# A change to a kernel

A Trainium2 kernel in raw Bass. Each change is traced through the code before it is run; then its result is given, and at the end why.

## The inputs

From the reference program:

~~~python
kernel_name = 'mk_decoder_preln_d2_seqx_r8_96b17c'
~~~

The reference program's inputs, by name, type and shape:

~~~text
x: float32 [4, 512, 128]
ctx_1024: float32 [4, 32, 128]
mask_1xSxS2_ff0: float32 [1, 512, 32]
mask_BxS2_bf0: bool [4, 32]
L0_attn_W_in: float32 [128, 4096]
L0_attn_b_in: float32 [4096]
L0_attn_W_out: float32 [1024, 128]
L0_attn_b_out: float32 [128]
L0_xattn_kernel_q: float32 [1, 1, 128, 128]
L0_xattn_kernel_k: float32 [1, 1, 128, 128]
L0_xattn_kernel_v: float32 [1, 1, 128, 128]
L0_xattn_bias_q: float32 [128]
L0_xattn_bias_k: float32 [128]
L0_xattn_bias_v: float32 [128]
L0_ffn_q_w: float32 [128, 128]
L0_ffn_q_b: float32 [128]
L0_ffn_k_w: float32 [128, 64]
L0_ffn_k_b: float32 [64]
L0_ffn_v_w: float32 [128, 64]
L0_ffn_v_b: float32 [64]
L0_ffn_o_w: float32 [128, 128]
L0_ffn_o_b: float32 [128]
L0_ffn_router_w: float32 [128, 8]
L0_ffn_router_b: float32 [8]
L0_ffn_w1: float32 [8, 128, 256]
L0_ffn_b1: float32 [8, 256]
L0_ffn_w2: float32 [8, 256, 128]
L0_ffn_b2: float32 [8, 128]
L1_attn_wq: float32 [128, 1024]
L1_attn_wk: float32 [128, 1024]
L1_attn_wv: float32 [128, 1024]
L1_attn_wo: float32 [1024, 128]
L1_attn_q_norm_w: float32 [1024]
L1_attn_k_norm_w: float32 [1024]
L1_xattn_Wq: float32 [128, 128]
L1_xattn_bq: float32 [128]
L1_xattn_Wkv: float32 [128, 256]
L1_xattn_bkv: float32 [256]
L1_xattn_Wout: float32 [128, 128]
L1_xattn_bout: float32 [128]
L1_ffn_w_gate: float32 [352, 128]
L1_ffn_w_up: float32 [352, 128]
L1_ffn_w_down: float32 [128, 352]
~~~

## The kernel

This version passes the check below. Parts that the changes do not touch are left out, as marked.

~~~python
from contextlib import ExitStack
import numpy as np
import concourse.bass as bass
from concourse import mybir
P = 128
B = 4
S = 512
QT = S // P
CK = 32
BANK = 512
BANKS = 8
H0, E0 = 16, 64
# ... lines 13 to 21 left out
TILES1 = [(0, 128, 0, 0), (128, 112, 112, 1), (240, 112, 224, 1), (352, 112, 336, 1), (464, 48, 384, 2)]
HX, DX = 16, 8
FI = 352
FCH = [(0, 128), (128, 128), (256, 96)]
BLK = 16
ALU = mybir.AluOpType
ACT = mybir.ActivationFunctionType
AX = mybir.AxisListType
# ... lines 30 to 67 left out
    at, places = 0, {}
# ... lines 69 to 73 left out
    jobs = [(("tb", i), 1, [("bias_cols", i + 1)]) for i in range(2)]
# ... lines 75 to 110 left out
    jobs = [(("tb", 2), 1, [("expand_cols", 1)])]
# ... lines 112 to 151 left out
def stage_d_jobs():
    jobs = [(("gt", i), 1, [("gram_turned", i + 1)]) for i in range(4)]
# ... lines 154 to 157 left out
    steps = B * len(TILES1)
    def start(n):
        b, ti = divmod(n, len(TILES1))
        out = []
        if ti == 0:
            for h in range(HD1):
                out += [(("dQ", b, h), 1, [("d_q", HD1 * b + h + 1)]), (("dK", b, h), 1, [("d_k", HD1 * b + h + 1)])]
            if b + 1 < B:
                out += [(("yt", b + 1, m), 1, [("xqk", 2 * (b + 1) + m + 1)]) for m in range(2)]
        return out + [(("dS", n), 2, [("d_biased", n + 1)]), (("dV", n), 2, [("d_v", n + 1)])]
    def finish(n):
        out = [(("dY", n), 2, [("d_y", n + 1)])]
        b, ti = divmod(n, len(TILES1))
        return out + ([(("out1", b), 1, [("x_new", 3 * B + b + 1)])] if ti == len(TILES1) - 1 else [])
    jobs += start(0) + start(1)
    for n in range(steps):
        if n + 2 < steps:
# ... lines 175 to 209 stand in the diff
    fulls, user, placed = [0] * BANKS, [[]] * BANKS, {}
    for key, size, read in jobs:
        pos += -pos % size
# ... lines 213 to 219 left out
        placed[key] = (k, size, fulls[k], waits)
        pos += size
    return placed
def decoder_kernel(nc, a, out, stop=6):
    places, n_consts = constant_places()
    placed = place_jobs(psum_jobs())
    with ExitStack() as ctx:
        def sb(name, shape, dt=F32):
            return ctx.enter_context(nc.sbuf_tensor(name, shape, dt))
        sems = {}
        def sem(name):
            if name not in sems:
                sems[name] = ctx.enter_context(nc.semaphore(name))
            return sems[name]
        PS = ctx.enter_context(nc.psum_tensor("PS", [P, BANKS, BANK], F32))
        full_sem = [ctx.enter_context(nc.semaphore(f"bank_full{k}")) for k in range(BANKS)]
        def bank(key):
            k, size = placed[key][:2]
            return PS[:, k, :] if size == 1 else PS[:, k:k + size, :]
        def full(eng, key):
            k, _, value, _ = placed[key]
            eng.wait_ge(full_sem[k], value)
# ... lines 242 to 245 left out
        ident = const("ident")
        identb = sb("identb", [P, P], BF16)
        X = sb("X", [P, B, QT, P])
        Y = sb("Y", [P, B, QT, P])
# ... lines 250 to 287 left out
        def carve(at, shape, dt=F32):
            n = int(np.prod(shape))
            words = n if dt == F32 else n // 2
            t = ARENA[:, at:at + words]
            if dt != F32:
                t = t.bitcast(dt)
            if len(shape) > 1:
                names = "abcd"[:len(shape)]
                t = t.rearrange(f"p ({' '.join(names)}) -> p {' '.join(names)}",
                                **{c: s for c, s in zip(names, shape)})
            return t, at + words
        HT, at = carve(0, [2, PAIRS, S])
        D, at = carve(at, [2, 2, QT, S])
        MQ, at = carve(at, [2, S])
        SK, at = carve(at, [2, S])
        KSQ, at = carve(at, [S])
        VA, at = carve(at, [3, QT, P])
        GA, at = carve(at, [3, S])
        LR, at = carve(at, [S])
        RR, at = carve(at, [S])
        GR, at = carve(at, [S])
        K2, at = carve(at, [2, QT, 2])
        WPAIR, at = carve(at, [2, S])
        WSUM, at = carve(at, [2, 2, S])
# ... lines 312 to 318 left out
        WX, at = carve(0, [2, GROUPS, P])
        VC, at = carve(at, [2, QT, HC, 32])
        V32, at = carve(at, [2, S])
        HI, at = carve(at, [2, S], BF16)
        R1, at = carve(at, [2, S])
        MID, at = carve(at, [2, S], BF16)
        KST, at = carve(at, [S], BF16)
        QS, at = carve(at, [2, S], BF16)
        KM, at = carve(at, [2, 4, S], BF16)
        NMX, at = carve(at, [2, QT, 4])
        RMX, at = carve(at, [QT, 4])
        TMX, at = carve(at, [2, QT, P], BF16)
        AOS, at = carve(at, [2, S])
        RCP, at = carve(at, [QT, 4])
        AOTOK, at = carve(at, [2, QT, HC * KPH])
        AOT, at = carve(at, [S])
        PT_SLOTS = 12
        PT, end = carve(at, [PT_SLOTS, 2, S])
        CT, at = carve(at, [B, S])
        ACC, at = carve(at, [2, S])
        TMP, at = carve(at, [2, S])
        H1, at = carve(at, [2, 2, S])
# ... lines 341 to 348 left out
        WQT, at = carve(at, [3, 3 * P])
        W_SCRATCH = []
        for shape in ([4, 32], [FI], [FI], [FI]):
            t, at = carve(at, shape)
            W_SCRATCH.append(t)
        FW, at = {}, 26700
# ... lines 355 to 362 left out
        WGU = flat_kvg[:, 2304:2304 + 2 * FI].rearrange("p (i n) -> p i n", i=2)
        WD = Wout[:, 0:3, :]
        QT1, at = carve(0, [HD1, S])
        KT1, at = carve(at, [HD1, S])
        V1, at = carve(at, [4, HD1 * P])
        SM, at = carve(at, [3, HD1, P])
        PT1, at = carve(at, [2, HD1, P])
        YT1, at = carve(at, [HD1, S])
        XQK, at = carve(at, [2, 2, S])
        YM, at = carve(at, [2, QT, P])
        NM1, at = carve(at, [3, HD1])
        SUM1, at = carve(at, [3, HD1])
        RC1, at = carve(at, [3, HD1])
        SS, at = carve(at, [B, 2, QT])
        RL, at = carve(at, [B, 2, QT])
        RMS, at = carve(at, [B, 2, QT])
        BM, at = carve(at, [3, HD1, P])
# ... lines 380 to 382 left out
        EW = {}
        at = 0
# ... lines 385 to 387 left out
        MK8 = sb("MK8", [P, B * CK], U8)
        MB = sb("MB", [P, B, CK])
        KTX, at = carve(0, [B, CK])
        CT4, at = carve(at, [B, 4 * CK])
        V4, at = carve(at, [2, P])
        VX, at = carve(at, [B, 4, P])
# ... lines 394 to 415 stand in the diff
                     "mask_bias", "f_weights_in", "f_wq", "f_w", "f_yq", "f_x", "f_silu", "f_h", "f_hq", "f_ht", "x_final"):
            sem(name)
# ... lines 418 to 428 left out
        def tensor_c(pe, begin, done):
# ... lines 430 to 438 left out
                    pe.wait_ge(sem("xt_ready"), 2 * B + b + 1)
# ... lines 440 to 473 left out
            def values(w):
                b, g = divmod(w, GROUPS)
                pe.wait_ge(sem("c_v"), b + 1)
                o = begin(("cV4", w))
                for kt in range(QT):
                    for j in range(4):
                        n = 8 * w + 4 * (kt // 2) + j
                        pe.wait_ge(sem("c_exp"), n + 1)
                        mm = pe.matmul(o[32 * j:32 * j + 32, :], VC[:, b % 2, kt, 4 * g + j, :],
                                       PT[:, n % PT_SLOTS, kt % 2, :], start=kt == 0, stop=kt == QT - 1)
                done(mm, ("cV4", w))
# ... lines 485 to 566 left out
        def scalar_c(act):
# ... lines 568 to 579 left out
            def out_copy(w):
                full(act, ("cV4", w))
                if w >= 2:
                    full(act, ("cA", w - 2))
                act.copy(AOS[:, w % 2], bank(("cV4", w))).then_inc(sem("c_aos"), 1)
# ... lines 585 to 626 left out
        def vector_c(dve, link):
# ... lines 628 to 745 left out
            for i in range(B * NE):
# ... lines 747 to 755 left out
                        dve.wait_ge(sem("x_new"), 2 * B + b - 1)
# ... lines 757 to 760 left out
                dve.tensor_tensor(TMP[:, i % 2].rearrange("p (t d) -> p t d", t=QT),
                                  bank(("h2", i)).rearrange("p (t d) -> p t d", t=QT),
                                  CMB[:, b * QT:(b + 1) * QT, e].unsqueeze(2).to_broadcast([P, QT, P]),
                                  ALU.mult).then_inc(sem("weighed"), 1)
                if e == NE - 1:
                    dve.wait_ge(sem("summed"), i + 1)
                    dve.wait_ge(sem("xy"), b + 1)
                    dve.scalar_tensor_tensor(out=X[:, b], in0=ACC[:, b % 2].rearrange("p (t d) -> p t d", t=QT),
                                             scalar=0.3, in1=X[:, b], op0=ALU.mult, op1=ALU.add).then_inc(sem("x_new"), 1)
        def pool_c(pool):
            for b in range(B):
                pool.wait_ge(sem("ln_y"), 2 * B + b + 1)
                pool.tensor_tensor(X[:, b], X[:, b], Y[:, b], ALU.add).then_inc(sem("xy"), 1)
            for i in range(B * NE):
                b = i // NE
                pool.wait_ge(sem("weighed"), i + 1)
                pool.wait_ge(sem("acc_set"), b + 1)
                if i:
# ... lines 779 to 784 stand in the diff
            for i in range(4):
                m, half = divmod(i, 2)
                o = begin(("gt", i))
                if i == 0:
                    pe.wait_ge(sem("x_new"), 3 * B)
# ... lines 790 to 802 left out
            for b in range(B):
                pe.wait_ge(sem("xt_ready"), 3 * B + b + 1)
# ... lines 805 to 860 left out
            for n in range(STEPS1):
                if n + 2 < STEPS1:
# ... lines 863 to 868 stand in the diff
                for h in range(HD1):
                    mm = pe.transpose(o[:, h, 0:nq], SM[0:nq, n % 3, h, :], ident[0:nq, 0:nq])
                done(mm, ("dT", n))
            finish(STEPS1 - 1)
        def scalar_d(act, rstd, xt_out):
# ... lines 874 to 878 left out
            for m in range(2):
                full(act, ("gg", m))
                act.copy(GM[:, m, :], bank(("gg", m))[:, 0:P]).then_inc(sem("gram"), 1)
# ... lines 882 to 892 left out
            def turn_y(b):
                for m in range(2):
                    full(act, ("yt", b, m))
                    act.copy(XQK[:, b % 2, m], bank(("yt", b, m))).then_inc(sem("xqk"), 1)
            def start(n):
                b, ti = divmod(n, len(TILES1))
                if ti == 0:
                    for h in range(HD1):
                        full(act, ("dK", b, h))
                        c = NCOL["L1_attn_k_norm_w"] + h
                        act.activation(KT1[:, h], bank(("dK", b, h)), ACT.Copy, scale=BN[:, c:c + 1]).then_inc(sem("d_k"), 1)
                    if b + 1 < B:
                        turn_y(b + 1)
            def softmax(n):
                nq = TILES1[n % len(TILES1)][1]
                act.wait_ge(sem("d_max"), n + 1)
                for h in range(HD1):
                    act.activation(SM[0:nq, n % 3, h], SM[0:nq, n % 3, h], ACT.Exp, bias=NM1[0:nq, n % 3, h:h + 1],
                                   accum_out=SUM1[0:nq, n % 3, h:h + 1]).then_inc(sem("d_exp"), 1)
            def turned(n):
                nq = TILES1[n % len(TILES1)][1]
                full(act, ("dT", n))
                act.copy(PT1[:, n % 2, :, 0:nq], bank(("dT", n)).rearrange("p k (h c) -> p (k h) c", c=P)[:, :, 0:nq]
                         ).then_inc(sem("d_pt"), 1)
# ... lines 917 to 933 stand in the diff
                    full(dve, ("z", b, m))
                    if b:
                        dve.wait_ge(sem("ss"), b)
                    dve.tensor_tensor(ZY[:, m], Y[:, b], bank(("z", b, m)).rearrange("p (t d) -> p t d", t=QT),
                                      ALU.mult).then_inc(sem("zy"), 1)
                dve.wait_ge(sem("zy"), 2 * b + 2)
                dve.tensor_reduce(SS[:, b], ZY, AX.X, ALU.add).then_inc(sem("ss"), 1)
            def scale_y(b):
                dve.wait_ge(sem("r_rms"), b + 1)
                for m in range(2):
# ... lines 944 to 947 left out
                    dve.tensor_tensor(YM[:, m], Y[:, b], RMS[:, b, m].unsqueeze(2).to_broadcast([P, QT, P]),
                                      ALU.mult).then_inc(sem("ym"), 1)
            def start(n):
# ... lines 951 to 964 left out
                dve.scalar_tensor_tensor(out=SM[0:nq, n % 3].rearrange("p h c -> p (h c)"),
                                         in0=bank(("dS", n))[0:nq].rearrange("p k c -> p (k c)"), scalar=SCALE1,
                                         in1=BM[0:nq, kind].rearrange("p h c -> p (h c)"),
                                         op0=ALU.mult, op1=ALU.add).then_inc(sem("d_biased"), 1)
                dve.wait_ge(sem("d_biased"), n + 1)
                dve.tensor_reduce(NM1[0:nq, n % 3], SM[0:nq, n % 3], AX.X, ALU.max, negate=True).then_inc(sem("d_max"), 1)
# ... lines 971 to 982 left out
            def weights(n):
                nq = TILES1[n % len(TILES1)][1]
                dve.wait_ge(sem("d_exp"), HD1 * (n + 1))
                link(dve.reciprocal(RC1[0:nq, n % 3], SUM1[0:nq, n % 3]))
                dve.tensor_tensor(SM[0:nq, n % 3], SM[0:nq, n % 3],
                                  RC1[0:nq, n % 3].unsqueeze(2).to_broadcast([nq, HD1, P]), ALU.mult).then_inc(sem("d_norm"), 1)
            scale_y(0)
# ... lines 990 to 1000 stand in the diff
        def tensor_e(pe, begin, done, ln_turn):
            pe.wait_ge(sem("e_weights_in"), 16 * 6)
            o = begin(("eK", 0))
            done(pe.matmul(o[:, 0:P], EW["k"], CTXT[:], start=True, stop=True), ("eK", 0))
            pe.wait_ge(sem("e_ctx4"), 1)
# ... lines 1006 to 1017 stand in the diff
                pe.wait_ge(sem("e_kx"), b + 1)
# ... lines 1019 to 1058 stand in the diff
                act.activation(QTX[:, b], bank(("eQ", b)), ACT.Identity, bias=BN[:, c:c + 1]).then_inc(sem("e_q"), 1)
            def turned(n):
                b, t = divmod(n, QT)
# ... lines 1062 to 1079 stand in the diff
            dve.tensor_copy(CT4.rearrange("p b (r j) -> p b r j", r=4),
                            CTXT[:].rearrange("p (b j) -> p b j", b=B).unsqueeze(2).to_broadcast([P, B, 4, CK])
                            ).then_inc(sem("e_ctx4"), 1)
            dve.wait_ge(sem("e_k"), 1)
            for b in range(B):
                dve.tensor_tensor(KX[:, b], KTX[:, b].unsqueeze(1).to_broadcast([P, HX, CK]),
                                  const("xhead").unsqueeze(2).to_broadcast([P, HX, CK]), ALU.mult).then_inc(sem("e_kx"), 1)
            for b in range(B):
                full(dve, ("eV", b))
                if b >= 2:
                    dve.wait_ge(sem("e_vx"), b - 1)
                dve.tensor_tensor(V4[:, b % 2], bank(("eV", b))[:, 0:P], EW["bias_v"], ALU.add).then_inc(sem("e_v4"), 1)
# ... lines 1092 to 1106 stand in the diff
                    dve.wait_ge(sem("e_exp"), n - 2)
                if n >= 2:
                    dve.wait_ge(sem("e_shift"), n - 1)
                dve.scalar_tensor_tensor(out=SE[:, n % 3], in0=bank(("eS", n)).rearrange("p (h j) -> p h j", h=HX),
                                         scalar=SCALEX, in1=MB[:, b].unsqueeze(1).to_broadcast([P, HX, CK]),
                                         op0=ALU.mult, op1=ALU.add).then_inc(sem("e_biased"), 1)
                dve.wait_ge(sem("e_biased"), n + 1)
# ... lines 1114 to 1128 stand in the diff
                pool.wait_ge(sem("ln_y"), 4 * B + b + 1)
                pool.tensor_tensor(X[:, b], X[:, b], EW["bias_out"].unsqueeze(1).to_broadcast([P, QT, P]),
# ... lines 1131 to 1137 stand in the diff
            r = slice(0, rows)
            amax, sc, rc, short = (scratch[0][r, k, 0:blocks] for k in range(4))
            by = lambda t: t[r, 0:n].rearrange("p (k i) -> p k i", i=BLK)
            wide = lambda t: t.unsqueeze(2).to_broadcast([rows, blocks, BLK])
            v = src.rearrange("p (k i) -> p k i", i=BLK)
# ... lines 1143 to 1145 left out
            link(dve.reciprocal(rc, sc))
            link(dve.tensor_scalar(short, rc, 1.0 - 2.0 ** -24, None, ALU.mult))
            link(dve.tensor_tensor(by(scratch[1]), v, wide(short), ALU.mult))
            link(dve.tensor_scalar(M.bitcast(U32), A.bitcast(U32), 0x7F800000, None, ALU.bitwise_and))
            link(dve.tensor_scalar(M, M, 1.0, 3.0 * 2.0 ** 21, ALU.max, ALU.mult))
            link(dve.tensor_tensor(T, A, M, ALU.add))
# ... lines 1152 to 1244 stand in the diff
            for b in range(B):
                sp.dma_start(X[:, b], a["x"][b].rearrange("(t p) d -> p t d", p=P)).then_inc(sem("x_in"), 16)
            w_in = a["L0_attn_W_in"].rearrange("d (h k e) -> d k h e", k=4, e=E0)
            for half in range(2):
                sp.dma_start(WQ[:, :, half, :], w_in[:, 0]).then_inc(sem("win_in"), 16)
            for kind in range(3):
                sp.dma_start(WKVG[:, kind], w_in[:, kind + 1]).then_inc(sem("win_in"), 16)
            b_in = a["L0_attn_b_in"].rearrange("(r e) -> r e", e=E0)
            for half in range(2):
                sp.dma_start(BROW[:, half * 64:half * 64 + 64], b_in).then_inc(sem("rows_in"), 16)
            for name in NCOL:
                src = a[name]
                src = src.rearrange("e (c f) -> (e c) f", f=P) if name == "L0_ffn_b1" else src.rearrange("(r f) -> r f", f=P)
                sp.dma_start(NROW[NCOL[name]:NCOL[name] + src.shape[0], :], src).then_inc(sem("rows_in"), 16)
            sp.dma_start(BV[:], a["L0_attn_b_in"].rearrange("(h k e) -> h k e", k=4, e=E0)[:, 2, :]
                         .partition_broadcast(P)).then_inc(sem("bcast_in"), 16)
            sp.dma_start(Bout[:], a["L0_attn_b_out"].partition_broadcast(P)).then_inc(sem("bcast_in"), 16)
            sp.dma_start(Wout[:], a["L0_attn_W_out"].rearrange("(c p) d -> p c d", p=P)).then_inc(sem("bcast_in"), 16)
            for i, name in enumerate(("kernel_q", "kernel_k", "kernel_v")):
                sp.dma_start(XK[:, i, :], a["L0_xattn_" + name][0, 0]).then_inc(sem("xw_in"), 16)
            sp.dma_start(BXV[:], a["L0_xattn_bias_v"].partition_broadcast(P)).then_inc(sem("xw_in"), 16)
            sp.dma_start(CTX[:], a["ctx_1024"].rearrange("b s d -> (b s) d")).then_inc(sem("xw_in"), 16)
# ... lines 1267 to 1282 left out
            if stop > 3:
                sp.wait_ge(sem("g_sb"), UNITS)
                for t, src in ((WQK1[0], a["L1_attn_wq"]), (WQK1[1], a["L1_attn_wk"]), (WV1, a["L1_attn_wv"]),
                               (WO1, a["L1_attn_wo"].rearrange("(h p) d -> p h d", p=P))):
                    sp.dma_start(t, src).then_inc(sem("d_weights_in"), 16)
                sp.dma_start(MK8[:], a["mask_BxS2_bf0"].rearrange("b s -> (b s)").partition_broadcast(P)
                             ).then_inc(sem("d_weights_in"), 16)
                sp.wait_ge(sem("h_done"), UNITS)
                for name in ("gate", "up"):
                    w = a["L1_ffn_w_" + name]
                    for c, (r0, n) in enumerate(FCH):
                        sp.dma_start(FW[name][0:n, c * P:(c + 1) * P], w[r0:r0 + n, :]).then_inc(sem("f_weights_in"), 16)
                sp.dma_start(FW["down"], a["L1_ffn_w_down"]).then_inc(sem("f_weights_in"), 16)
                sp.wait_ge(sem("weighed"), B * NE)
                sp.wait_ge(sem("x_new"), 3 * B)
                sp.dma_start(BM, a["window_bias"].rearrange("p (k h c) -> p k h c", k=3, h=HD1)
                             ).then_inc(sem("bias_in"), 16)
                wkv = a["L1_xattn_Wkv"]
                for name, src in (("q", a["L1_xattn_Wq"]), ("k", wkv[:, 0:P]), ("v", wkv[:, P:2 * P]),
                                  ("out", a["L1_xattn_Wout"]), ("bias_v", a["L1_xattn_bkv"][P:2 * P].partition_broadcast(P)),
                                  ("bias_out", a["L1_xattn_bout"].partition_broadcast(P))):
# ... lines 1304 to 1310 stand in the diff
            for b in range(B):
                sp.wait_ge(sem("x_new"), (stop - 1) * B + b + 1)
                sp.dma_start(out[b].rearrange("(t p) d -> p t d", p=P), X[:, b]).then_inc(sem("out_done"), 16)
            sp.wait_ge(sem("out_done"), 16 * B)
        LOADS_XW = 16 * 9
        @block.tensor
        def _(pe):
            order = iter(placed)
            def begin(key):
                assert next(order) == key, key
                for name, value in placed[key][3].items():
                    pe.wait_ge(sem(name), value)
                return bank(key)
            def done(mm, key):
                mm.then_inc(full_sem[placed[key][0]], 1)
# ... lines 1326 to 1330 left out
            def ln_turn(k, b):
                pe.wait_ge(sem("ln_y"), k * B + b + 1)
                transposes(("ln", k, b), Y[:, b])
# ... lines 1334 to 1359 left out
            def scores(u):
                pe.wait_ge(sem("mq_scaled"), 2 * u + 2)
                pe.wait_ge(sem("mq_squared"), 2 * u + 2)
                pe.wait_ge(sem("k_sb"), 2 * u + 2)
                for c in range(8):
                    hd, kt = divmod(c, QT)
                    o = begin(("S", u, c))
                    done(pe.matmul(o, SK[:, hd, kt * P:(kt + 1) * P], MQ[:, hd, :], start=True, stop=True),
                         ("S", u, c))
# ... lines 1369 to 1383 left out
            def project_out(b):
                pe.wait_ge(sem("h_done"), (b + 1) * PAIRS)
                o = begin(("out0", b))
                for t in range(QT):
                    for p in range(PAIRS):
                        mm = pe.matmul(o[:, t * P:(t + 1) * P], HT[:, b % 2, p, t * P:(t + 1) * P], Wout[:, p, :],
                                       start=p == 0, stop=p == PAIRS - 1)
                done(mm, ("out0", b))
# ... lines 1392 to 1400 left out
            pe.wait_ge(sem("xt_ready"), B)
# ... lines 1402 to 1431 left out
                pe.wait_ge(sem("xt_ready"), B + b + 1)
# ... lines 1433 to 1460 left out
        def _(act):
            def rstd(k, b, eps="eps_ln"):
                act.wait_ge(sem("ln_stats"), k * B + b + 1)
                act.activation(RSTD[:, b, 0], MV[:, b, :, 1], ACT.Ln, bias=const(eps)).then_inc(sem("ln_log"), 1)
                act.wait_ge(sem("ln_log"), k * B + b + 1)
                act.activation(RSTD[:, b, 1], RSTD[:, b, 0], ACT.Exp, scale=-0.5).then_inc(sem("ln_rstd"), 1)
            def xt_out(k, b):
                full(act, ("ln", k, b))
                act.copy(XT[:, b], bank(("ln", k, b))).then_inc(sem("xt_ready"), 1)
# ... lines 1470 to 1481 left out
            def weights(u):
                act.preload_act_table_set("natural_log_exp_and_others")
                for hd in range(2):
                    d = D[:, u % 2, hd].rearrange("p k q -> p (k q)")
                    act.wait_ge(sem("rooted"), 2 * u + hd + 1)
                    act.activation(d, d, ACT.Ln, bias=const("eps_w")).then_inc(sem("logged"), 1)
                    if hd == 0 and u >= 1:
                        row_sums(u - 1)
                    if hd == 0 and u + 1 < UNITS:
                        squares(u + 1)
                for hd in range(2):
                    d = D[:, u % 2, hd].rearrange("p k q -> p (k q)")
                    act.wait_ge(sem("logged"), 2 * u + hd + 1)
                    act.activation(d, d, ACT.Exp, scale=-2.0).then_inc(sem("w_ready"), 1)
# ... lines 1496 to 1551 left out
        def _(dve):
            steps = [0]
            def link(ins):
                steps[0] += 1
                ins.then_inc(sem("dve_chain"), 1)
                dve.wait_ge(sem("dve_chain"), steps[0])
            def stats(k, b):
                if k:
                    dve.wait_ge(sem("x_new"), (k - 1) * B + b + 1)
                else:
                    dve.wait_ge(sem("x_in"), 16 * B)
                for t in range(QT):
                    ins = dve.bn_stats(STAT[:, b, t, :], X[:, b, t, :])
                link(ins)
                for t in range(QT):
                    ins = dve.bn_aggr(MV[:, b, t, :], STAT[:, b, t, :])
                ins.then_inc(sem("ln_stats"), 1)
            def normalize(k, b):
                dve.wait_ge(sem("ln_rstd"), k * B + b + 1)
                dve.wait_ge(sem("ln_stats"), k * B + b + 1)
                for t in range(QT):
                    ins = dve.tensor_scalar(Y[:, b, t, :], X[:, b, t, :], MV[:, b, t, 0:1],
                                            RSTD[:, b, 1, t:t + 1], ALU.subtract, ALU.mult)
                ins.then_inc(sem("ln_y"), 1)
            def layernorm(k):
                for b in range(B):
                    stats(k, b)
                    if b:
                        normalize(k, b - 1)
                normalize(k, B - 1)
# ... lines 1582 to 1621 left out
                dve.tensor_scalar(D[:, u % 2, hd, kt, :], bank(("S", u, c)), K2[:, u % 2, kt, hd:hd + 1], 1e-30,
                                  ALU.add, ALU.max).then_inc(sem("guarded"), 1)
# ... lines 1624 to 1628 left out
            def add_to_stream(k, b, key):
                full(dve, key)
                dve.tensor_tensor(X[:, b], X[:, b], bank(key).rearrange("p (t d) -> p t d", t=QT),
                                  ALU.add).then_inc(sem("x_new"), 1)
# ... lines 1633 to 1676 left out
            dve.tensor_tensor(xtmp, bank(("xv", 0))[:, 0:P], BXV[:], ALU.add).then_inc(sem("xv_sum"), 1)
# ... lines 1678 to 1680 left out
            for b in range(B):
                r = slice(b * CK, (b + 1) * CK)
                dve.wait_ge(sem("xs_relu"), b + 1)
                dve.tensor_tensor(LT[r, b], LT[r, b], MT[r, :], ALU.add).then_inc(sem("logits"), 1)
            for b in range(B):
                full(dve, ("xo", b))
                dve.scalar_tensor_tensor(out=X[:, b], in0=bank(("xo", b)).rearrange("p (t d) -> p t d", t=QT),
                                         scalar=0.0, in1=X[:, b], op0=ALU.max, op1=ALU.add
                                         ).then_inc(sem("x_new"), 1)
            if stop > 2:
# ... lines 1691 to 1701 stand in the diff
            pool.wait_ge(sem("row_set"), 1)
            pool.memset(QKROW[:, GROUPS:].rearrange("o g (j r) -> o (g j) r", r=32)[:, :, 24:27], 1.0
                        ).then_inc(sem("row_set"), 1)
            def sum_weights(u):
                for hd in range(2):
# ... lines 1707 to 1715 left out
                    pool.tensor_tensor(WSUM[:, u % 2, hd], WPAIR[:, 0], WPAIR[:, 1], ALU.add).then_inc(sem("w_summed"), 1)
            def scale_gates(u):
# ... lines 1718 to 1721 left out
                pool.tensor_tensor(GR, GA[:, u % 3, :], RR, ALU.mult).then_inc(sem("gr"), 1)
            pool.wait_ge(sem("bcast_in"), 48)
            for b in range(B):
                pool.wait_ge(sem("ln_y"), b + 1)
# ... lines 1726 to 1755 left out
~~~

## The check

Each version is built for the chip and then run in the instruction-level simulator with its race detector on. The run must end, and the outputs must be finite and agree with the reference within bounds. A version can fail by a data race, a semaphore race, a deadlock, NaN or inf, wrong values, a read of memory that it has not written, or a refusal by the build. The simulator fills memory that was never written with NaN and refuses most reads of bytes that still belong to an earlier tile.

## Change 1, to the kernel above

~~~diff
--- before.py
+++ after.py
@@ -175,35 +175,50 @@
             jobs += start(n + 2)
         if n:
             jobs += finish(n - 1)
+        if n >= 8 and (n - 3) % len(TILES1) == 0:
+            jobs += [(("ln", 4, n // len(TILES1) - 1), 1, [("xt_ready", 4 * B + n // len(TILES1))])]
         jobs += [(("dT", n), 2, [("d_pt", n + 1)])]
     return jobs + finish(steps - 1)
 def stage_e_jobs():
     jobs = [(("eK", 0), 1, [("e_k", 1)])]
     jobs += [(("eV", b), 1, [("e_v4", b + 1)]) for b in range(B)]
-    jobs += [(("ln", 4, b), 1, [("xt_ready", 4 * B + b + 1)]) for b in range(B)]
+    jobs += [(("ln", 4, B - 1), 1, [("xt_ready", 5 * B)])]
     jobs += [(("eQ", b), 1, [("e_q", b + 1)]) for b in range(B)]
     steps = B * QT
-    jobs += [(("eS", n), 1, [("e_biased", n + 1)]) for n in range(2)]
+    def scores(n):
+        return [(("eS", n), 1, [("e_biased", n + 1)])]
+    def values(b):
+        return [(("eO", b), 1, [("e_o", b + 1)])]
+    def project_out(b):
+        return [(("eX", b), 1, [("x_new", 4 * B + b + 1)])]
+    def turn_quantized(b):
+        return [(("fX", b), 1, [("f_x", b + 1)])]
+    for n in range(4):
+        jobs += scores(n)
     for n in range(steps):
-        if n + 2 < steps:
-            jobs += [(("eS", n + 2), 1, [("e_biased", n + 3)])]
+        b, t = divmod(n, QT)
+        if n + 4 < steps:
+            jobs += scores(n + 4)
         jobs += [(("eT", n), 1, [("e_pt", n + 1)])]
-        if n % QT == QT - 1:
-            b = n // QT
-            jobs += [(("eO", b), 1, [("e_o", b + 1)]), (("eX", b), 1, [("x_new", 4 * B + b + 1)])]
-    return jobs
+        if t == 0 and b:
+            jobs += values(b - 1)
+        if t == 1 and b:
+            jobs += project_out(b - 1)
+        if t == 0 and b >= 2:
+            jobs += turn_quantized(b - 2)
+    return jobs + values(B - 1) + project_out(B - 1) + turn_quantized(B - 2)
 def stage_f_jobs():
-    jobs = [(("fX", b), 1, [("f_x", b + 1)]) for b in range(B)]
-    steps = B * QT
+    jobs = [(("fX", B - 1), 1, [("f_x", B)])]
+    steps = B * QT // 2
     def start(n):
-        return [(("fG", n), 1, [("f_silu", n + 1)]), (("fU", n), 1, [("f_h", n + 1)])]
-    jobs += start(0) + start(1)
+        return [(("fG", n), 2, [("f_silu", n + 1)]), (("fU", n), 2, [("f_h", n + 1)])]
+    jobs += start(0)
     for n in range(steps):
-        if n + 2 < steps:
-            jobs += start(n + 2)
+        if n + 1 < steps:
+            jobs += start(n + 1)
         if n:
             jobs += [(("fD", n - 1), 1, [("x_final", n)])]
-        jobs += [(("fT", n), 1, [("f_ht", n + 1)])]
+        jobs += [(("fT", n), 2, [("f_ht", n + 1)])]
     return jobs + [(("fD", steps - 1), 1, [("x_final", steps)])]
 def place_jobs(jobs):
     pos = 0
@@ -394,22 +409,22 @@
         KX, at = carve(at, [B, HX, CK])
         QTX, at = carve(at, [B, S])
         SE, at = carve(at, [3, HX, CK])
-        PE1, at = carve(at, [3, HX, CK])
+        PE1, at = carve(at, [5, HX, CK])
         NME, at = carve(at, [2, HX])
-        SUE, at = carve(at, [2, HX])
-        RCE, at = carve(at, [2, HX])
+        SUE, at = carve(at, [3, HX])
+        RCE, at = carve(at, [3, HX])
         PTE, at = carve(at, [2, 4, S])
         OTE, at = carve(at, [2, S])
         X_SCRATCH = []
-        for shape in ([4, 32], [S], [S], [S]):
+        for shape in ([4, 2 * FI // BLK], [2 * FI], [2 * FI], [2 * FI]):
             t, at = carve(at, shape)
             X_SCRATCH.append(t)
         YQ, at = carve(at, [2, QT, P])
         XQT, at = carve(at, [B, S])
-        SG, at = carve(at, [3, FI])
-        HF, at = carve(at, [FI])
-        HQ, at = carve(at, [2, FI])
-        HQT, at = carve(at, [2, 3, P])
+        SG, at = carve(at, [2, 2, FI])
+        HF, at = carve(at, [2, FI])
+        HQ, at = carve(at, [2, 2, FI])
+        HQT, at = carve(at, [2, 2, 3 * P])
         for name in ("d_weights_in", "bias_in", "e_weights_in", "gram_turned", "gram", "zy", "ss", "r_log", "r_rms", "ym",
                      "xqk", "d_q", "d_k", "d_biased", "d_v", "d_max", "d_exp", "d_norm", "d_pt", "d_y", "e_k", "e_v4",
                      "e_vx", "e_kx", "e_ctx4", "e_q", "e_biased", "e_shift", "e_exp", "e_rc", "e_p", "e_pt", "e_o", "xb4",
@@ -779,6 +794,11 @@
                     pool.wait_ge(sem("summed"), i)
                 pool.tensor_tensor(ACC[:, b % 2], ACC[:, b % 2], TMP[:, i % 2], ALU.add).then_inc(sem("summed"), 1)
         STEPS1 = B * len(TILES1)
+        def stats_next(n):
+            b = n // len(TILES1) - 1
+            return b if n % len(TILES1) == 0 and 0 <= b < B - 1 else None
+        def turn_next(n):
+            return stats_next(n - 3)
         SCALE1 = float(P ** -0.5)
         def tensor_d(pe, begin, done, ln_turn):
             pe.wait_ge(sem("d_weights_in"), 80)
@@ -863,6 +883,8 @@
                     start(n + 2)
                 if n:
                     finish(n - 1)
+                if turn_next(n) is not None:
+                    ln_turn(4, turn_next(n))
                 nq = TILES1[n % len(TILES1)][1]
                 pe.wait_ge(sem("d_norm"), n + 1)
                 o = begin(("dT", n)).rearrange("p k (h c) -> p (k h) c", c=P)
@@ -917,17 +939,20 @@
             turn_y(0)
             start(0)
             start(1)
+            softmax(0)
             for n in range(STEPS1):
-                early = n > 0 and (n + 2) % len(TILES1) == 0
-                if early:
+                if n:
                     turned(n - 1)
+                if stats_next(n - 1) is not None:
+                    rstd(4, stats_next(n - 1))
                 if n + 2 < STEPS1:
                     start(n + 2)
-                softmax(n)
-                if n and not early:
-                    turned(n - 1)
+                if n + 1 < STEPS1:
+                    softmax(n + 1)
+                if turn_next(n) is not None:
+                    xt_out(4, turn_next(n))
             turned(STEPS1 - 1)
-        def vector_d(dve, link, layernorm, add_to_stream):
+        def vector_d(dve, link, layernorm, stats, normalize, add_to_stream):
             layernorm(3)
             for b in range(B):
                 for m in range(2):
@@ -990,11 +1015,15 @@
             start(0)
             start(1)
             for n in range(STEPS1):
+                weights(n)
+                if stats_next(n - 2) is not None:
+                    normalize(4, stats_next(n - 2))
                 if n + 2 < STEPS1:
                     start(n + 2)
                 if n:
                     finish(n - 1)
-                weights(n)
+                if stats_next(n) is not None:
+                    stats(4, stats_next(n))
             finish(STEPS1 - 1)
         STEPS = B * QT
         SCALEX = float(DX ** -0.5)
@@ -1006,12 +1035,17 @@
             for b in range(B):
                 o = begin(("eV", b))
                 done(pe.matmul(o[:, 0:P], CT4[:, b], EW["v"], start=True, stop=True), ("eV", b))
-            for b in range(B):
-                ln_turn(4, b)
+            ln_turn(4, B - 1)
             for b in range(B):
                 pe.wait_ge(sem("xt_ready"), 4 * B + b + 1)
                 o = begin(("eQ", b))
                 done(pe.matmul(o, EW["q"], XT[:, b], start=True, stop=True), ("eQ", b))
+            def turn_quantized(b):
+                pe.wait_ge(sem("f_yq"), b + 1)
+                o = begin(("fX", b))
+                for t in range(QT):
+                    mm = pe.transpose(o[:, t * P:(t + 1) * P], YQ[:, b % 2, t, :], ident)
+                done(mm, ("fX", b))
             def scores(n):
                 b, t = divmod(n, QT)
                 pe.wait_ge(sem("e_q"), b + 1)
@@ -1019,40 +1053,48 @@
                 o = begin(("eS", n))
                 done(pe.matmul(o, QTX[:, b, t * P:(t + 1) * P], KX[:, b].rearrange("p h j -> p (h j)"), start=True, stop=True),
                      ("eS", n))
-            scores(0)
-            scores(1)
+            def values(b):
+                pe.wait_ge(sem("e_pt"), QT * (b + 1))
+                pe.wait_ge(sem("e_vx"), b + 1)
+                o = begin(("eO", b))
+                for g in range(4):
+                    mm = pe.matmul(o, VX[:, b, g, :], PTE[:, b % 2, g, :], start=g == 0, stop=g == 3)
+                done(mm, ("eO", b))
+            def project_out(b):
+                pe.wait_ge(sem("e_o"), b + 1)
+                o = begin(("eX", b))
+                for k in range(QT):
+                    mm = pe.matmul(o[:, k * P:(k + 1) * P], OTE[:, b % 2, k * P:(k + 1) * P], EW["out"], start=True, stop=True)
+                done(mm, ("eX", b))
+            for n in range(4):
+                scores(n)
             for n in range(STEPS):
                 b, t = divmod(n, QT)
-                if n + 2 < STEPS:
-                    scores(n + 2)
+                if n + 4 < STEPS:
+                    scores(n + 4)
                 pe.wait_ge(sem("e_p"), n + 1)
                 o = begin(("eT", n))
-                p = PE1[:, n % 3].rearrange("p h j -> p (h j)")
+                p = PE1[:, n % 5].rearrange("p h j -> p (h j)")
                 for g in range(4):
                     mm = pe.transpose(o[:, g * P:(g + 1) * P], p[:, g * P:(g + 1) * P], ident)
                 done(mm, ("eT", n))
-                if t == QT - 1:
-                    pe.wait_ge(sem("e_pt"), n + 1)
-                    pe.wait_ge(sem("e_vx"), b + 1)
-                    o = begin(("eO", b))
-                    for g in range(4):
-                        mm = pe.matmul(o, VX[:, b, g, :], PTE[:, b % 2, g, :], start=g == 0, stop=g == 3)
-                    done(mm, ("eO", b))
-                    pe.wait_ge(sem("e_o"), b + 1)
-                    o = begin(("eX", b))
-                    for k in range(QT):
-                        mm = pe.matmul(o[:, k * P:(k + 1) * P], OTE[:, b % 2, k * P:(k + 1) * P], EW["out"], start=True, stop=True)
-                    done(mm, ("eX", b))
+                if t == 0 and b:
+                    values(b - 1)
+                if t == 1 and b:
+                    project_out(b - 1)
+                if t == 0 and b >= 2:
+                    turn_quantized(b - 2)
+            values(B - 1)
+            project_out(B - 1)
+            turn_quantized(B - 2)
         def scalar_e(act, rstd, xt_out):
             full(act, ("eK", 0))
             act.wait_ge(sem("x_new"), 4 * B)
             c = NCOL["L1_xattn_bkv"]
             act.activation(KTX.rearrange("p b j -> p (b j)"), bank(("eK", 0))[:, 0:P], ACT.Identity,
                            bias=BN[:, c:c + 1]).then_inc(sem("e_k"), 1)
-            for b in range(B):
-                rstd(4, b)
-            for b in range(B):
-                xt_out(4, b)
+            rstd(4, B - 1)
+            xt_out(4, B - 1)
             c = NCOL["L1_xattn_bq"]
             for b in range(B):
                 full(act, ("eQ", b))
@@ -1062,18 +1104,30 @@
                 full(act, ("eT", n))
                 act.copy(PTE[:, b % 2, :, t * P:(t + 1) * P], bank(("eT", n)).rearrange("p (g q) -> p g q", g=4)
                          ).then_inc(sem("e_pt"), 1)
-                if t == QT - 1:
-                    full(act, ("eO", b))
-                    act.copy(OTE[:, b % 2], bank(("eO", b))).then_inc(sem("e_o"), 1)
-            for n in range(STEPS):
-                act.wait_ge(sem("e_shift"), n + 1)
+            def out_copy(b):
+                full(act, ("eO", b))
+                act.copy(OTE[:, b % 2], bank(("eO", b))).then_inc(sem("e_o"), 1)
+            for n in range(STEPS + 3):
+                b, t = divmod(n, QT)
+                if t == 1 and b >= 2:
+                    rstd(5, b - 2)
+                if n < STEPS:
+                    act.wait_ge(sem("e_shift"), n + 1)
+                    if n >= 5:
+                        full(act, ("eT", n - 5))
+                    act.activation(PE1[:, n % 5], SE[:, n % 3], ACT.Exp).then_inc(sem("e_exp"), 1)
                 if n >= 3:
-                    full(act, ("eT", n - 3))
-                act.activation(PE1[:, n % 3], SE[:, n % 3], ACT.Exp).then_inc(sem("e_exp"), 1)
-                if n:
-                    turned(n - 1)
-            turned(STEPS - 1)
-        def vector_e(dve, link, layernorm, add_to_stream):
+                    turned(n - 3)
+                if t == 3 and 1 <= b < B:
+                    out_copy(b - 1)
+                if t == 3 and b >= 2:
+                    quantized_out(act, b - 2)
+            out_copy(B - 1)
+            quantized_out(act, B - 2)
+        def quantized_out(act, b):
+            full(act, ("fX", b))
+            act.copy(XQT[:, b], bank(("fX", b))).then_inc(sem("f_x"), 1)
+        def vector_e(dve, link, stats, normalize, add_to_stream):
             dve.wait_ge(sem("x_new"), 4 * B)
             link(dve.tensor_copy(MB[:].rearrange("p b j -> p (b j)"), MK8[:]))
             dve.tensor_scalar(MB[:], MB[:], -3e38, 10.0, ALU.mult, ALU.mult).then_inc(sem("mask_bias"), 1)
@@ -1092,15 +1146,10 @@
                 dve.wait_ge(sem("e_v4"), b + 1)
                 dve.tensor_tensor(VX[:, b], V4[:, b % 2].unsqueeze(1).to_broadcast([P, 4, P]),
                                   const("vhead").rearrange("p (g c) -> p g c", g=4), ALU.mult).then_inc(sem("e_vx"), 1)
-            layernorm(4)
+            stats(4, B - 1)
+            normalize(4, B - 1)
             dve.wait_ge(sem("mask_bias"), 1)
-            def sums(n):
-                dve.wait_ge(sem("e_exp"), n + 1)
-                if n >= 2:
-                    dve.wait_ge(sem("e_p"), n - 1)
-                link(dve.tensor_reduce(SUE[:, n % 2], PE1[:, n % 3], AX.X, ALU.add))
-                dve.reciprocal(RCE[:, n % 2], SUE[:, n % 2]).then_inc(sem("e_rc"), 1)
-            for n in range(STEPS):
+            def shift(n):
                 b, t = divmod(n, QT)
                 full(dve, ("eS", n))
                 if n >= 3:
@@ -1114,15 +1163,37 @@
                 link(dve.tensor_reduce(NME[:, n % 2], SE[:, n % 3], AX.X, ALU.max))
                 dve.tensor_tensor(SE[:, n % 3], SE[:, n % 3], NME[:, n % 2].unsqueeze(2).to_broadcast([P, HX, CK]),
                                   ALU.subtract).then_inc(sem("e_shift"), 1)
-                if n:
-                    sums(n - 1)
-                if n >= QT + 1 and (n - 1) % QT == 0:
-                    pb = (n - 1) // QT - 1
-                    if pb == 0:
+            def sums(n):
+                dve.wait_ge(sem("e_exp"), n + 1)
+                if n >= 3:
+                    dve.wait_ge(sem("e_p"), n - 2)
+                link(dve.tensor_reduce(SUE[:, n % 3], PE1[:, n % 5], AX.X, ALU.add))
+                dve.reciprocal(RCE[:, n % 3], SUE[:, n % 3]).then_inc(sem("e_rc"), 1)
+            for n in range(STEPS + 2):
+                b, t = divmod(n, QT)
+                if n < STEPS:
+                    shift(n)
+                if n >= 2:
+                    sums(n - 2)
+                if b >= 2 and t == 0:
+                    if b == 2:
                         dve.wait_ge(sem("xb4"), B)
-                    add_to_stream(4, pb, ("eX", pb))
-            sums(STEPS - 1)
+                    add_to_stream(4, b - 2, ("eX", b - 2))
+                    stats(5, b - 2)
+                if b >= 2 and t == 1:
+                    normalize(5, b - 2)
+                if b >= 2 and t == 2:
+                    quantize_y(dve, link, b - 2)
+            quantize_y(dve, link, B - 2)
             add_to_stream(4, B - 1, ("eX", B - 1))
+            stats(5, B - 1)
+        def quantize_y(dve, link, b):
+            dve.wait_ge(sem("ln_y"), 5 * B + b + 1)
+            if b:
+                dve.wait_ge(sem("f_yq"), b)
+            if b >= 2:
+                full(dve, ("fX", b - 2))
+            quantize(dve, link, X_SCRATCH, P, Y[:, b].rearrange("p t d -> p (t d)"), S, YQ[:, b % 2].rearrange("p t d -> p (t d)"), "f_yq")
         def pool_e(pool):
             pool.wait_ge(sem("e_weights_in"), 16 * 6)
             for b in range(B):
@@ -1131,7 +1202,7 @@
                                    ALU.add).then_inc(sem("xb4"), 1)
             for n in range(STEPS):
                 pool.wait_ge(sem("e_rc"), n + 1)
-                pool.tensor_tensor(PE1[:, n % 3], PE1[:, n % 3], RCE[:, n % 2].unsqueeze(2).to_broadcast([P, HX, CK]),
+                pool.tensor_tensor(PE1[:, n % 5], PE1[:, n % 5], RCE[:, n % 3].unsqueeze(2).to_broadcast([P, HX, CK]),
                                    ALU.mult).then_inc(sem("e_p"), 1)
         def quantize(dve, link, scratch, rows, src, n, dst, name):
             blocks = n // BLK
@@ -1152,93 +1223,85 @@
             link(dve.tensor_tensor(T, T, M, ALU.subtract))
             dve.tensor_tensor(dst.rearrange("p (k i) -> p k i", i=BLK), by(scratch[3]), wide(sc), ALU.mult
                               ).then_inc(sem(name), 1)
+        STEPSF = B * QT // 2
         def tensor_f(pe, begin, done):
-            for b in range(B):
-                pe.wait_ge(sem("f_yq"), b + 1)
-                o = begin(("fX", b))
-                for t in range(QT):
-                    mm = pe.transpose(o[:, t * P:(t + 1) * P], YQ[:, b % 2, t, :], ident)
-                done(mm, ("fX", b))
+            pe.wait_ge(sem("f_yq"), B)
+            o = begin(("fX", B - 1))
+            for t in range(QT):
+                mm = pe.transpose(o[:, t * P:(t + 1) * P], YQ[:, (B - 1) % 2, t, :], ident)
+            done(mm, ("fX", B - 1))
             pe.wait_ge(sem("f_w"), 3)
             def start(n):
-                b, t = divmod(n, QT)
+                b, t = divmod(2 * n, QT)
                 pe.wait_ge(sem("f_x"), b + 1)
                 for i, key in enumerate(("fG", "fU")):
                     o = begin((key, n))
-                    done(pe.matmul(o[:, 0:FI], XQT[:, b, t * P:(t + 1) * P], WGU[:, i, :], start=True, stop=True), (key, n))
+                    for j in range(2):
+                        mm = pe.matmul(o[:, j, 0:FI], XQT[:, b, (t + j) * P:(t + j + 1) * P], WGU[:, i, :], start=True, stop=True)
+                    done(mm, (key, n))
             def down(n):
                 pe.wait_ge(sem("f_ht"), n + 1)
                 o = begin(("fD", n))
-                for c, (r0, k) in enumerate(FCH):
-                    mm = pe.matmul(o[:, 0:P], HQT[0:k, n % 2, c, :], WD[0:k, c, :], start=c == 0, stop=c == 2)
+                for j in range(2):
+                    for c, (r0, k) in enumerate(FCH):
+                        mm = pe.matmul(o[:, j * P:(j + 1) * P], HQT[0:k, n % 2, j, c * P:(c + 1) * P], WD[0:k, c, :],
+                                       start=c == 0, stop=c == 2)
                 done(mm, ("fD", n))
             start(0)
-            start(1)
-            for n in range(STEPS):
-                if n + 2 < STEPS:
-                    start(n + 2)
+            for n in range(STEPSF):
+                if n + 1 < STEPSF:
+                    start(n + 1)
                 if n:
                     down(n - 1)
                 pe.wait_ge(sem("f_hq"), n + 1)
                 o = begin(("fT", n))
-                for c, (r0, k) in enumerate(FCH):
-                    mm = pe.transpose(o[0:k, c * P:(c + 1) * P], HQ[:, n % 2, r0:r0 + k], ident)
+                for j in range(2):
+                    for c, (r0, k) in enumerate(FCH):
+                        mm = pe.transpose(o[0:k, j, c * P:(c + 1) * P], HQ[:, n % 2, j, r0:r0 + k], ident)
                 done(mm, ("fT", n))
-            down(STEPS - 1)
+            down(STEPSF - 1)
         def scalar_f(act, rstd):
-            for b in range(B):
-                rstd(5, b)
-            for b in range(B):
-                full(act, ("fX", b))
-                act.copy(XQT[:, b], bank(("fX", b))).then_inc(sem("f_x"), 1)
+            rstd(5, B - 1)
+            quantized_out(act, B - 1)
             def silu(n):
                 full(act, ("fG", n))
-                if n >= 3:
-                    act.wait_ge(sem("f_h"), n - 2)
-                act.activation(SG[:, n % 3], bank(("fG", n))[:, 0:FI], ACT.Silu).then_inc(sem("f_silu"), 1)
+                if n >= 2:
+                    act.wait_ge(sem("f_h"), n - 1)
+                act.activation(SG[:, n % 2], bank(("fG", n))[:, :, 0:FI], ACT.Silu).then_inc(sem("f_silu"), 1)
             def turned(n):
                 full(act, ("fT", n))
                 if n >= 2:
                     full(act, ("fD", n - 2))
-                act.copy(HQT[:, n % 2, 0:2, :].rearrange("p c d -> p (c d)"), bank(("fT", n))[:, 0:2 * P])
-                act.copy(HQT[0:96, n % 2, 2, :], bank(("fT", n))[0:96, 2 * P:3 * P]).then_inc(sem("f_ht"), 1)
+                act.copy(HQT[:, n % 2, :, 0:2 * P], bank(("fT", n))[:, :, 0:2 * P])
+                act.copy(HQT[0:96, n % 2, :, 2 * P:3 * P], bank(("fT", n))[0:96, :, 2 * P:3 * P]).then_inc(sem("f_ht"), 1)
             silu(0)
-            silu(1)
-            for n in range(STEPS):
-                if n + 2 < STEPS:
-                    silu(n + 2)
+            for n in range(STEPSF):
+                if n + 1 < STEPSF:
+                    silu(n + 1)
                 turned(n)
-        def vector_f(dve, link, stats, normalize):
-            for b in range(B):
-                stats(5, b)
-                if b:
-                    normalize(5, b - 1)
+        def vector_f(dve, link, normalize):
             normalize(5, B - 1)
-            dve.wait_ge(sem("ln_y"), 6 * B)
-            for b in range(B):
-                if b:
-                    dve.wait_ge(sem("f_yq"), b)
-                if b >= 2:
-                    full(dve, ("fX", b - 2))
-                quantize(dve, link, X_SCRATCH, P, Y[:, b].rearrange("p t d -> p (t d)"), S, YQ[:, b % 2].rearrange("p t d -> p (t d)"), "f_yq")
+            quantize_y(dve, link, B - 1)
             dve.wait_ge(sem("f_yq"), B)
             def add(n):
-                b, t = divmod(n, QT)
+                b, t = divmod(2 * n, QT)
                 full(dve, ("fD", n))
-                dve.tensor_tensor(X[:, b, t], X[:, b, t], bank(("fD", n))[:, 0:P], ALU.add).then_inc(sem("x_final"), 1)
-            for n in range(STEPS):
+                dve.tensor_tensor(X[:, b, t:t + 2], X[:, b, t:t + 2], bank(("fD", n))[:, 0:2 * P].rearrange("p (t d) -> p t d", t=2),
+                                  ALU.add).then_inc(sem("x_final"), 1)
+            for n in range(STEPSF):
                 dve.wait_ge(sem("f_silu"), n + 1)
                 full(dve, ("fU", n))
                 if n:
                     dve.wait_ge(sem("f_hq"), n)
-                dve.tensor_tensor(HF, SG[:, n % 3], bank(("fU", n))[:, 0:FI], ALU.mult).then_inc(sem("f_h"), 1)
+                dve.tensor_tensor(HF, SG[:, n % 2], bank(("fU", n))[:, :, 0:FI], ALU.mult).then_inc(sem("f_h"), 1)
                 dve.wait_ge(sem("f_h"), n + 1)
                 if n >= 2:
                     full(dve, ("fT", n - 2))
-                quantize(dve, link, X_SCRATCH, P, HF, FI, HQ[:, n % 2], "f_hq")
+                quantize(dve, link, X_SCRATCH, P, HF.rearrange("p t n -> p (t n)"), 2 * FI,
+                         HQ[:, n % 2].rearrange("p t n -> p (t n)"), "f_hq")
                 if n:
                     add(n - 1)
-            add(STEPS - 1)
+            add(STEPSF - 1)
         @block.sync
         def _(sp):
             sp.dma_start(C[:], a["consts"]).then_inc(sem("consts_in"), 16)
@@ -1304,7 +1367,7 @@
                     sp.dma_start(EW[name], src).then_inc(sem("e_weights_in"), 16)
             if stop == 6:
                 for b in range(B):
-                    sp.wait_ge(sem("x_final"), QT * (b + 1))
+                    sp.wait_ge(sem("x_final"), QT // 2 * (b + 1))
                     sp.dma_start(out[b].rearrange("(t p) d -> p t d", p=P), X[:, b]).then_inc(sem("out_done"), 16)
                 sp.wait_ge(sem("out_done"), 16 * B)
                 return
@@ -1691,11 +1754,11 @@
                 layernorm(2)
                 vector_c(dve, link)
             if stop > 3:
-                vector_d(dve, link, layernorm, add_to_stream)
+                vector_d(dve, link, layernorm, stats, normalize, add_to_stream)
             if stop > 4:
-                vector_e(dve, link, layernorm, add_to_stream)
+                vector_e(dve, link, stats, normalize, add_to_stream)
             if stop > 5:
-                vector_f(dve, link, stats, normalize)
+                vector_f(dve, link, normalize)
         @block.gpsimd
         def _(pool):
             pool.memset(QKROW[:], 0.0).then_inc(sem("row_set"), 1)
~~~

### Trace

1. Hunks in order.
   - Job lists: `("ln", 4, b)` for b<3 moves into stage D. Stage E gets scores four ahead, delayed `values`/`project_out`, and `fX` for b<3. Stage F halves its steps and uses two-bank `fG`, `fU`, `fT`.
   - Carves: PE1 3→5, SUE/RCE 2→3, wider X_SCRATCH, SG, HF, HQ, HQT.
   - Stage D: `stats_next`, `turn_next`; scalar softmax runs one ahead; vector runs `weights` first and adds stats/normalize(4).
   - Stage E: tensor, scalar and vector loops are reordered, the pool loop takes the new slots; `quantize_y` and `quantized_out` appear.
   - Stage F: pairs of tiles. The output wait becomes `QT // 2 * (b + 1)`. Call arguments change.

2. Job order against PE order, stage D. Jobs: `n >= 8 and (n - 3) % 5 == 0` gives n=8, 13, 18 with b = n//5-1 = 0, 1, 2. PE: `turn_next(n)=stats_next(n-3)`; n=8 gives stats_next(5)=0, n=13 gives 1, n=18 gives 2; n=3 gives b=-1, so None. Both sit after finish(n-1) and before dT. The read counts 4B+n//5 = 17, 18, 19 equal 4B+b+1. This closes.

3. Stage E order. Jobs per step: scores(n+4), eT, values at t==0, project_out at t==1, turn_quantized at t==0 with b>=2. At t=0 with b=2: eT 8, eO 1, fX 0. PE prints the same order, and the tails match (eO 3, eX 3, fX 2). Stage F: fX 3, start(0), then start(n+1), fD n-1, fT n on both sides. The assertion in `begin` holds.

4. Does layernorm 4 of block b see a finished X[b] during stage D? `stats(4,b)` waits `x_new >= 3B+b+1`. `out1` b is the last tile's finish: n=5b+4, issued by `finish(n-1)` at iteration 5b+5. At vector iteration n=5 the order is weights(5), start(7), finish(4), stats(4,0). If finish performs add_to_stream for out1, x_new reaches 13 on this queue first; its lines are left out, but the job read name `x_new` 3B+b+1 fits. The wait closes the RAW in any case.

5. Does Y[:,0] get overwritten while stage D still uses it? Stage D reads Y[b] in `zy`, `scale_y(b)` on DVE and, through YM, in `yt`. normalize(4,0) is at iteration 7. scale_y(0) is first; scale_y(b+1) is presumably inside start at ti==0. ZY and YM for batch 0 are done long before. PE ln_turn(3,0) reads of Y[0] were completed before xt_ready, which d_q depends on. Does another instruction read Y[0] later? `turn_y` reads XQK from YM banks, not Y. Closed for the printed readers.

6. XT[:,b] overwritten by xt_out(4,b) at n=8. In stage D, PE reads XT[b] for `z` and V. Do `dV` matmuls for batch 0 use XT[0] to tile 4? The dV of n=4 precedes dT(8) on PE. ACT's xt_out waits for the ("ln",4,0) bank full value, incremented by a PE matmul issued after all dV/dQ of batch 0. The Trainium skill's TensorE page states matmuls start and complete in program order, so that wait covers them. This closes.

7. Deadlock in stage D. ACT iteration n: turned(n-1), rstd at n=6 (stats_next(5)), start(n+2), softmax(n+1), xt_out at n=8. DVE: weights(n), normalize at n=7, start(n+2), finish(n-1), stats at n=5.
   - ACT softmax(n+1) needs d_max n+2, from DVE start(n+1), issued in DVE iteration n-1. DVE weights(n) needs d_exp of softmax(n), from ACT iteration n-1, before ACT's start(n+2).
   - rstd(4,0) at ACT n=6 waits ln_stats 17 from DVE iteration 5, whose finish(4) needs dY(4) and out1. PE finish(4) runs in PE iteration 5, after dT(4) and start(7). PE needs d_pt 5, from ACT turned(4), iteration 5. No cycle.
   - normalize(4,0) at DVE n=7 waits ln_rstd from ACT n=6, after turned(5), which needs dT(5), d_norm 6: DVE iteration 5. Fine.
   - PE at n=8: ln_turn waits ln_y 17, from DVE iteration 7. ACT xt_out at n=8 comes after softmax(9), which needs d_max 10: DVE start(9), iteration 7. dT(8) needs weights(8), needing softmax(8). Fine.
   - ACT start at n+2=5: dK(1) bank and turn_y(2) are at ACT n=3. turn_y(2) needs PE's `yt` 2 in start(5), PE iteration 3, before dT(3), waiting on `ym` from DVE scale_y(2). If that is in DVE start(5), it is in iteration 3, after weights(3), needing softmax(3) from ACT iteration 2. No loop.

8. SM slots are n%3. DVE start(n+2) writes slot (n+2)%3=(n-1)%3, previously read by dT(n-1) on PE. The guard sits in the left-out 951–964. dT(n-1) depends only on weights(n-1), so such a wait cannot block. NM1 and SUM1 mod 3: softmax(n+1) writes SUM1 slot (n+1)%3, last read by weights(n-2), and its d_max wait implies start(n+1), after weights(n-1) on DVE. PT1 n%2 is untouched.

9. Stage E pipeline. PE1 slot n%5: exp(n) waits full eT(n-5). Pool(n) waits e_rc n+1. SUE/RCE slot n%3: sums(n) waits e_p n-2, meaning pool(n-3) finished. SE slot n%3: shift(n) waits e_exp n-2 = exp(n-3) complete. NME is n%2 with e_shift n-1. All hold.
   - PTE slot b%2: turned(8) writes slot 0, read by eO(0). ACT at n=11 issues turned(8), before out_copy? out_copy(b-1) at t==3: n=7 gives out_copy(0), earlier, and waits full eO 0. For b=3, turned(12) at n=15 follows out_copy(1) at n=11. Closed.
   - OTE slot: out_copy(2) at n=15 overwrites slot 0, read by eX(0). PE eX(0) is at step 5; eO(2) is at step 12, and in-order completion covers it.

10. Deadlock in stage E. ACT n: exp(n), turned(n-3), so eT(n) read comes at ACT n+3. PE step n needs e_p n+1, from sums(n) at DVE n+2, needing exp(n).
   - DVE n=8: shift(8), sums(6), add_to_stream(4,0), needing eX(0) at PE step 5, e_o 1 from ACT n=7, after exp(7): e_shift 8 from DVE 7. turned(4) needs eT(4), e_p 5, DVE n=6. PE values(0) at step 4 needs e_pt 4: ACT n=6. Fine. PE step 5 issues scores(9) first, whose bank reuse wait concerns earlier jobs.
   - ACT n=9: rstd(5,0) needs stats at DVE 8. DVE 9 normalize(5,0) needs rstd, fed before exp(9). DVE 10 quantize(0). PE step 8 turn_quantized(0) needs f_yq 1 at DVE 10; scores(12), eT(8) come before it. DVE 10 needs exp(8), ACT 8; shift(10) needs eS(10), PE step 6. PE 8 needs e_p 9 from DVE 10. Fine. ACT n=11: quantized_out(0) needs fX 0; turned(8) needs eT(8).
   - PE step 8 blocks scores(13) at step 9; DVE 11 needs eS 11. Fine.

11. Tail. DVE n goes to 17. n=16: b=4, t=0: sums(14), add(2), stats(5,2). n=17: sums(15), normalize(5,2), which waits rstd(5,2) at ACT n=17 (t=1, b=4). ACT n=16: turned(13). ACT's n=15 out_copy(2) and quantized_out(1) need fX 1 at PE step 12, f_yq 2 from DVE n=14. eX(2) at PE step 13 needs e_o 3 at ACT 15. DVE 16 waits for eX(2): PE step 13 needs e_p 14, from sums(13) at DVE 15. Closed. ACT 17: turned(14) needs e_p 15 from DVE 16's sums(14), before the add. ACT 18: turned(15); t=2. Then out_copy(3), quantized_out(2). PE: values(3), project_out(3), turn_quantized(2). DVE: quantize_y(2), add(3). quantize_y(2) waits full fX 0. Fine.
   - Does ACT n=19 with t=3 miss anything? STEPS+3=19, so n=19 never runs; out_copy(3) and quantized_out(2) are explicit.

12. Bank rotation. `place_jobs` waits on the previous users' read counts. With scores four ahead, eS(n+4) may wait on a user eight banks earlier: between are eS, eT, eO, eX, fX. E.g. at step 8: eS12, eT8, eO1, fX0, eS13, eT9, eX1, eS14, eT10. eT10 reuses eS12's bank: e_biased 13 at DVE 12. PE at step 10 waits for that; DVE 12 needs e_exp 10 (ACT 9), eX(1) only after shift(12). Fine. eS13 (step 9) reuses the bank eight back: eS13←eS11,eT7 sequence: eS10,eT6,eS11,eT7,eS12,eT8,eO1,fX0,eS13: bank of eS10, consumed at DVE 10. eT9←eT6, turned at ACT 9. eX1←eS11: DVE 11. eS14←eT7: ACT 10. eS15 (step 11) ←eO1: e_o 2, out_copy(1) at ACT n=11, after exp(11), turned(8), needing eO1 already done. DVE 11 supplies exp(11); no need of eS15. eT11←fX0: f_x 1 at ACT n=11. Fine.
   - Step 12: eT10←eS12 and eT12←eT9 or so, ACT 12. Fine.

13. Y[b] for quantization: normalize(5,b) overwrites Y[b] which ln_turn(4,b) read. xt_ready of layer 4 precedes e_q, so eX(b). X: stats(5) reads X after x_new; no X writer until stage F.

14. Arena. X_SCRATCH: first shape [4,88], others [704]: YQ, XQT, SG [2,2,352], HF, HQ, HQT [2,2,384]. Sum from KTX start: KTX 128, CT4 512, V4 256, VX 2048, KX 2048, QTX 2048, SE 1536, PE1 2560, NME 32, SUE/RCE 96, PTE 4096, OTE 1024 = 16384. Scratch 352+2112=2464 → 18848; YQ 1024, XQT 2048 → 21920; SG 1408, HF 704, HQ 1408, HQT 1536 → 26976.

15. FW begins at `FW, at = {}, 26700`. The question is whether the tail of HQT meets live bytes there. Correction of step 14: the first scratch is [4, 704/16] = [4,44], 176 words, so the scratch is 2288 and HQT ends at 26800. It still passes 26700 by 100 words. ACT writes HQT only after `full(fT)`, and PE issues fT after `pe.wait_ge(sem("f_w"), 3)`. By its name and count, f_w marks the three weights taken out of FW; its increments are left out. The stage D layout from its own 0 also crosses this region: with HD1·P filling the two banks of dS, HD1=8 and SM, PT1, YT1 and the rest total more than 26800 words, so the arena is long enough.

16. Stage F slots. silu(n) waits f_h n-1, so the SG slot n%2 is free. HF waits f_hq n; HQ waits fT(n-2); HQT waits fD(n-2). fT writes partitions 0–95 of chunk 2, and reads are `[0:96]`. fD writes 256 columns, and the add reads 256. In fD the j=1 `start` clears bits of the bank after the j=0 group has ended, so by the PSUM page of the Trainium skill the finished data stays. Each fG half lies in its own bank, 352 ≤ 512.
   - Banks: fG, fU, fD, pad, fT make 8 per step. fU(n+1) needs f_h n+1 from DVE iteration n; fD(n-1) needs x_final n-1; fT(n) needs f_ht n. None needs a later PE job. Eight adds give x_final 8, matching `QT // 2 * (b + 1)` at b=3.

17. Bank rotation with the new D job at step 8: dS10, dV10, dY7, ln, pad, dT8. dT8 takes dS10's banks and waits d_biased 11, from DVE start(10) in iteration 8 after weights(8). Neither needs dT8. At step 9, dY8 takes ln's bank and waits xt_ready 17 from ACT iteration 8. Closed.

18. Pool may now add bias to X[0] during stage D. It waits `ln_y` 4B+b+1, raised after normalize(4,b) has read X[b], and add_to_stream waits `xb4` B. Closed.

19. No fault follows from the printed lines. The riskiest new access is xt_out(4,b) over XT[b] inside stage D, closed by the ln bank's full wait with in-order matmul completion. HQT's overlap with FW rests on `f_w`. The forecast is a pass.

Verdict before the run: it passes the check (chance of passing: 85 in 100).

### Result

The version passed the check.

## Why change 1 passed

A near version deadlocked:

~~~text
DeadlockException: Deadlock detected!
simulate(): machine quiescent with 7 timeline(s) still parked — deadlock:
  Core 0: PE is stuck at I-5876 (EventSemaphore, just before kernel.py:1239): f_x (Sem147) is 3 and must be >= 4. Everything found on this core that adds to it has run; ACT I-8081 (TensorCopy, kernel.py:1128) is the last in program order.
  Core 0: PL is stuck at I-12584 (EventSemaphore, just after kernel.py:1204): barrier_Pool_Activation_PE_DVE_SP_gather (Sem96) is 0 and must be >= 4. ACT I-12575 (Drain, just after kernel.py:1275) would add 1, but comes 35 instructions after I-8087, where ACT is stuck; 3 more instructions would add to it.
[cut]
~~~

From that version to this one:

~~~diff
--- before.py
+++ after.py
@@ -1124,4 +1124,5 @@
                     quantized_out(act, b - 2)
             out_copy(B - 1)
+            quantized_out(act, B - 2)
         def quantized_out(act, b):
             full(act, ("fX", b))
~~~

The tightest spot is the last quantized copies on ScalarE. The loop `for n in range(STEPS + 3)` ends at n=18, and `if t == 3 and b >= 2: quantized_out(act, b - 2)` fires only at n=11 and n=15, for blocks 0 and 1. Block 2 would need n=19. The line `quantized_out(act, B - 2)` after `out_copy(B - 1)` supplies it, and `scalar_f` supplies block 3, so `f_x` reaches 4.

The near version lacks exactly that line. Its message shows the shortfall: PE stuck on `f_x`, which "is 3 and must be >= 4", with everything found that adds to it already run. ACT's last adder is a TensorCopy.

The message does not name the waiting job. By the bank rotation it is likely `fU` 1, which returns to the bank of `fX` 3, whose reader count is `("f_x", B)`. If that wait were absent, `start(6)` would ask for the same 4. The rule comes from the code and the message: a wait needs increments that add up to at least its value.

The early layernorms hold by `stats` waiting on `x_new`, and by the `full` wait on ("ln", 4, b) before `XT[:, b]` is rewritten, given the in-order matmul completion that the Trainium skill states for TensorE.

The trace in hindsight. The forecast was right. Step 11 decided it: n=19 never runs, and "out_copy(3) and quantized_out(2) are explicit".

False steps:
- Step 5, "`turn_y` reads XQK from YM banks": it writes XQK from the `yt` banks; it still does not read Y.
- Step 8, "dT(n-1) depends only on weights(n-1)": by step 17 dT8 also waits `d_biased` 11, and PE issues `ln_turn(4, 0)` before it, which waits `ln_y` 17. Both come from DVE iterations 8 and 7, before start(11), so the wait still cannot block.
- Step 12, "eS15 (step 11) ←eO1": eight banks back is eT8. "eT11←fX0": it is eO1. "eT12←eT9 or so": it is fX0. All three waits are still met at ACT n=11.
- Step 14, "Scratch 352+2112=2464" and the end 26976: 176, 2288 and 26800, as step 15 corrects.
- Step 16, "fU(n+1) needs f_h n+1": at n=0 it is `f_x` 4 from fX 3, at n=1 `f_silu` 2 from fG 1. In the same way fD 0 waits `f_h` 2 from fU 1, and fT 0 waits `f_silu` 1 from fG 0. None of these needs a later PE job.

Steps 4 to 8 leaned on left-out lines; step 15 guessed `f_w` from its name and count. The pass settles these for the simulator only; the chip is not run.

To carry over. When a loop is software-pipelined by hand, list the trips on which each delayed call fires and check that the calls after the loop supply the missing ones. Then compare the total increments with the largest wait, bank-reuse waits included.
